# A change to a kernel

A Trainium2 kernel in raw Bass. Each change is traced through the code before it is run; then its result is given, and at the end why.

## The inputs

The reference program's inputs, by name, type and shape:

~~~text
L0_attn_a_x: float32 [4, 1024, 512]
L0_attn_a_Wqkv: float32 [512, 1536]
L0_attn_a_bqkv: float32 [1536]
L0_attn_a_Wo: float32 [512, 512]
L0_attn_a_bo: float32 [512]
L0_attn_b_W_in: float32 [5152, 512]
L0_attn_b_conv_w: float32 [4608, 1, 4]
L0_attn_b_conv_b: float32 [4608]
L0_attn_b_z_bias: float32 [512]
L0_attn_b_D: float32 [32]
L0_attn_b_W_out: float32 [512, 512]
L0_ffn_Wr: float32 [512, 8]
L0_ffn_br: float32 [8]
L0_ffn_Wd: float32 [8, 512, 16]
L0_ffn_bd: float32 [8, 16]
L0_ffn_Wu: float32 [8, 16, 512]
L0_ffn_bu: float32 [8, 512]
~~~

## The kernel

This version passes the check below. Parts that the changes do not touch are left out, as marked.

~~~python
from contextlib import ExitStack
import concourse.bass as bass
from concourse import mybir
F32 = mybir.dt.float32
F32R = mybir.dt.float32r
BF16 = mybir.dt.bfloat16
ALU = mybir.AluOpType
ACT = mybir.ActivationFunctionType
AX = mybir.AxisListType
P = 128
NB = 4
L = 1024
D = 512
TT = L // P
HALF = TT // 2
KT = D // P
HB = 512
HEADS, HS = 16, 32
GROUPS = HEADS * HS // P
SCALE = float(HS) ** -0.5
ORDER = [(0, 0), (0, 3), (0, 2), (0, 1), (1, 0), (1, 7), (1, 6), (1, 5), (1, 4), (1, 1), (1, 2), (1, 3)]
UNITS = len(ORDER)
SCORE_BANK = [2, 4, 2] + [4] * 7 + [2, 4]
BANK_FREE = [-1, 0, 1, 2, 4, 5, 6, 7, 8, 9, 3, 10]
AHEAD = [{2: (0, 1, 2, 3), 3: (4, 5), 4: (6, 7), 5: (8, 9, 10, 11), 6: (12, 13), 7: (14, 15)}] * 2
TURN_AT = 9
MAX_BANK = [0, 1, 2, 3, 0, 2, 0, 2]
MAX_FREE = [-1, -1, 0, 0, 2, 4, 5, 6]
PROJECT_AT = (4, 6, 8, 10)
def span(u):
    c, s = ORDER[u]
    t0 = max(c * HB, s * P)
    return c, s, t0, (c + 1) * HB - t0
NEG = -1.0e30
STACK = 3 * HS
E, R = 8, 16
ER = E * R
ZC = ER + E
BONUS = 3.0 * (1.0 - 1 / 1250)
NH, NS, HD = 32, 64, 16
PAIRS = NH // 2
CONV_TILES = (D + 2 * NH * NS) // P
Z_TILE = CONV_TILES
A_ROW = (CONV_TILES + KT) * P
TAPS = 4
XZ_BANK = [0, 2, 4, 2, 0, 2, 4, 2]
NC = L // P
EPS = 1e-5
WIN = 256
class Signal:
    def __init__(self, sem, per):
        self.sem, self.per = sem, per
    def wait(self, eng, n, k):
        eng.wait_ge(self.sem, n * self.per + (k + 1))
class Chain:
    def __init__(self, eng, sem, per, n):
        self.eng, self.sem, self.per, self.n, self.k = eng, sem, per, n, 0
    def done(self, ins):
        self.k += 1
        ins.then_inc(self.sem, 1)
    def wait(self):
        self.eng.wait_ge(self.sem, self.n * self.per + self.k)
    def link(self, ins):
        self.done(ins)
        self.wait()
    def end(self):
        assert self.k == self.per, (self.sem, self.k, self.per)
def bc(ap, axis, n):
    a = ap.unsqueeze(axis)
    s = list(a.shape)
    s[axis] = n
    return a.broadcast_to(s)
def hybrid_layer(nc, x, Wqkv, bqkv, Wo, bo, W_in, conv_w, conv_b, z_bias, Dskip, W_out,
                 Wr, br, Wd, bd, Wu, bu, out):
    with ExitStack() as ctx:
        def sb(name, shape, dt=F32, at=ctx):
            return at.enter_context(nc.sbuf_tensor(name, shape, dt))
        def sem(name):
            return ctx.enter_context(nc.semaphore(name))
        def signal(name, per):
            return Signal(sem(name), per)
        in_dram = nc.dram_tensor("in_t", (CONV_TILES + KT, P, KT * P), F32, kind="Internal").ap()
        wout_dram = nc.dram_tensor("wout_t", (P, KT * D), F32, kind="Internal").ap()
        X = sb("X", [P, TT, D])
# ... lines 85 to 99 left out
        after = sb("after", [P, P], F32R)
        onesr = sb("onesr", [P, P], F32R)
        ones = sb("ones", [P, P])
        before = sb("before", [P, E, E])
# ... lines 104 to 122 left out
        ps = ctx.enter_context(nc.psum_tensor("ps", [P, 8, HB], F32))
# ... lines 124 to 159 left out
        w_add = signal("w_add", TT)
# ... lines 161 to 182 left out
        g_exp = signal("g_exp", 2)
# ... lines 184 to 187 left out
        u_add = signal("u_add", TT)
        al_pe = signal("al_pe", TT)
        al_dve = signal("al_dve", TT)
# ... lines 191 to 242 left out
        SIGNALS_OF = {
# ... lines 244 to 251 left out
        def start(eng, name):
            for s in SIGNALS_OF[name]:
                eng.sem_inc(s.sem, 1)
        def barrier(eng, b):
            eng.sem_inc(s_tick, 1)
            eng.drain().then_inc(s_bar, 1)
            eng.wait_ge(s_bar, b * 5 + 10)
            eng.sem_inc(s_tick, 1)
        def first_barrier(eng):
            eng.drain().then_inc(s_bar, 1)
            eng.wait_ge(s_bar, 5)
            eng.sem_inc(s_tick, 1)
# ... lines 264 to 271 left out
        with ExitStack() as c:
            V = sb("V", [P, TT, D], at=c)
            VG = sb("VG", [P, TT, P], at=c)
            OT = sb("OT", [P, GROUPS, L], at=c)
# ... lines 276 to 279 left out
            QS = [sb(f"QS{i}", [STACK + 1, 2, L], F32R, at=c) for i in range(2)]
            KS = [sb(f"KS{i}", [STACK + 1, 2, L], F32R, at=c) for i in range(2)]
            EV = [[sb(f"EV{w}{i}", [P, L], F32R, at=c) for i in range(2)] for w in range(2)]
            PR = sb("PR", [P, 2, 2, HB], at=c)
            mneg = sb("mneg", [P, 2, TT], at=c)
            mrow = sb("mrow", [2 * TT, P], F32R, at=c)
            OS = sb("OS", [P, HB], at=c)
# ... lines 287 to 290 left out
            ge_ = sb("ge_", [P, TT, E], at=c)
            gex = sb("gex", [P, TT, E], at=c)
# ... lines 293 to 305 left out
        with ExitStack() as c:
# ... lines 307 to 314 left out
            CD = sb("CD", [P, NC, 2, P], at=c)
# ... lines 316 to 318 left out
            BT = sb("BT", [P, NC, P], at=c)
            LM = sb("LM", [P, 4, HB], at=c)
# ... lines 321 to 323 left out
            XP = sb("XP", [P, NC, 2, 2, HD], at=c)
# ... lines 325 to 331 left out
            SB_ = sb("SB", [P, NC, 2, HD], at=c)
# ... lines 333 to 342 left out
        LOADS = 50
        def stack(eng, hf, which=(0, 1)):
            for hh in range(2):
                j = 2 * hf + hh
                for w in which:
                    for r, part in enumerate(((0, 1, 0), (0, 0, 1))[w]):
                        eng.dma_start((QS, KS)[w][hf][r * HS:(r + 1) * HS, hh, :].bitcast(F32),
                                      EV[w][part][j * HS:(j + 1) * HS, :].bitcast(F32)).then_inc(s_stack[hf][hh], 16)
        @block.sync
        def _(sp):
            def load(dst, src, s=s_load):
                sp.dma_start(dst, src, allow_slow_non_contiguous=True).then_inc(s, 16)
            sp.sem_inc(s_ysave, 64)
            def load_rows(n, par):
                sp.dma_start(rows[:, par, :, :], W_in[bass.ds(n * D, D), :].rearrange("(r p) d -> p r d", p=P)
                             ).then_inc(s_pre_in[par], 16)
# ... lines 359 to 384 left out
            def group_weights(g):
                for w in range(2):
                    sp.dma_start(win_raw[:, 0, w, 1],
                                 Wqkv[:, bass.ds(g * P + w * D, P)].rearrange("(k p) n -> p k n", p=P)).then_inc(s_qkw, 16)
            def first_weights():
                sp.dma_start(wv_raw[:, 1], Wqkv[:, 2 * D:3 * D].rearrange("(k p) n -> p k n", p=P)).then_inc(s_wv, 16)
                group_weights(0)
# ... lines 392 to 402 left out
            with sp.Fori(0, NB) as b:
# ... lines 404 to 410 left out
                def maxima(g, hf):
                    m_act.wait(sp, b * 8 + g * 2 + hf, 1)
                    sp.dma_start(QS[hf][STACK:STACK + 1, :, :].bitcast(F32), mrow[:, :].bitcast(F32)).then_inc(s_mrow[hf], 16)
# ... lines 414 to 431 left out
                def xz_weights(t):
                    r = (0 if t % 2 else Z_TILE) + t // 2
                    sp.dma_start(win_raw[:, t % 2, 0, 1].rearrange("p k n -> p (k n)"), in_dram[r]).then_inc(s_xz[t % 2], 16)
                def pair_weights(j, par, w):
                    sp.dma_start(win_raw[:, par, w, 1].rearrange("p k n -> p (k n)"),
                                 in_dram[bass.ds(j + (KT + w * PAIRS), 1)].rearrange("a p f -> p (a f)")).then_inc(s_bc[par], 16)
# ... lines 438 to 449 left out
                def save_y(j, q):
                    if q == 0:
                        gate.wait(sp, b, m_)
                        sp.sem_inc(s_tick, 1)
                    y_dve.wait(sp, b * PAIRS + j, 1)
                    for c4 in range(4):
                        sp.dma_start(yt[q * 32:(q + 1) * 32, :].rearrange("p (a c l) -> p a c l", a=2, c=4)[:, :, c4, :],
                                     y1[c4 * 32:(c4 + 1) * 32, :, :]).then_inc(s_ysave, 16)
# ... lines 458 to 476 left out
                for t in range(TT):
                    u_add.wait(sp, b * 2 + 1, t + 1)
                    sp.dma_start(out[bass.ds(b, 1), t * P:(t + 1) * P, :].rearrange("a p d -> p (a d)"), X[:, t, :]
                                 ).then_inc(s_out[t], 16)
# ... lines 481 to 485 left out
        def _(pe):
# ... lines 487 to 512 left out
            def three(dst, hi_l, lo_l, hi_r, lo_r, first, last):
                pe.matmul(dst, hi_l, hi_r, start=first, stop=False)
                pe.matmul(dst, hi_l, lo_r, start=False, stop=False)
                return pe.matmul(dst, lo_l, hi_r, start=False, stop=last)
            def turn(n, t):
                ln_xh.wait(pe, n, t + 1)
                if t >= 2:
                    ln_lo.wait(pe, n, t - 1)
                for k in range(KT):
                    i = pe.transpose(ps[:, t % 2, k * P:(k + 1) * P], xh[:, t % 2, k * P:(k + 1) * P], ident[:, :])
                i.then_inc(ln_tp.sem, 1)
            def by_tile(n, product):
                for t in range(TT + 1):
                    if t < TT:
                        turn(n, t)
                    if t >= 1:
                        ln_lo.wait(pe, n, t)
                        product(t - 1, slice((t - 1) * P, t * P))
            def experts(n, f):
                def logits(t, tok):
                    if t >= 2:
                        z_dve.wait(pe, f, t - 1)
                    for k in range(KT):
                        i = three(ps[:, 2 + t % 2, 0:WIN], uh[:, k, tok], ul[:, k, tok],
                                  wdr[:, k, 0:WIN], wdr[:, k, ZC:ZC + WIN], k == 0, k == KT - 1)
                    i.then_inc(z_pe.sem, 1)
                by_tile(n, logits)
                for t in range(TT + 1):
                    if t < TT:
                        if t % HALF == 0:
                            g_w.wait(pe, f, t // HALF + 1)
                        if t >= 2:
                            t_act.wait(pe, f, t - 1)
                        pe.transpose(ps[:, t % 2, 0:P], hg[:, t, :], ident[:, :])
                        pe.transpose(ps[0:3 * E, t % 2, P:2 * P], w3[:, t, :].bitcast(F32), ident[:, :]).then_inc(t_pe.sem, 1)
                    if t >= 1:
                        q = t - 1
                        t_act.wait(pe, f, q + 1)
                        if q >= 4:
                            u_add.wait(pe, f, q - 3)
                        pe.matmul(ps[:, 4 + q % 4, :], hgT[:, q % 2, :], wu[:, :], start=True, stop=False)
                        pe.matmul(ps[:, 4 + q % 4, :], w3T[:, q % 2, :], bu3[:, :], start=False, stop=True).then_inc(u_pe.sem, 1)
            def row_product(product, n, ready_before, ready):
                def part(t, k):
                    return product(ps[:, t % 4, :], k, t * P, k == 0, k == KT - 1)
# ... lines 558 to 564 left out
                for t in range(4, TT):
                    w_add.wait(pe, n, t - 3)
                    for k in range(KT):
                        i = part(t, k)
                    i.then_inc(w_pe.sem, 1)
                w_add.wait(pe, n, TT - 2)
            with pe.Fori(0, NB) as b:
                def values(t, tok):
                    if t == 0:
                        wv_lo.wait(pe, b, 1)
                    if t >= 2:
                        v_done.wait(pe, b, t - 1)
                    for k in range(KT):
                        i = three(ps[:, 2 + t % 2, :], uh[:, k, tok], ul[:, k, tok], wv[:, 0, k, :], wv[:, 1, k, :],
                                  k == 0, k == KT - 1)
                    i.then_inc(v_pe.sem, 1)
                by_tile(b * 4, values)
                def project(g, ch, first=False):
                    w, c = ch // 2, ch % 2
                    if ch == 0:
                        qkw_lo.wait(pe, b * 4 + g, 1)
                    elif not first:
                        pj_lo.wait(pe, b * 4 + g, ch)
                    cols = slice(c * HB, (c + 1) * HB)
                    for k in range(KT):
                        i = three(ps[:, 4 + ch if first else 7, :], win[:, 0, w, 0, k, :], win[:, 0, w, 1, k, :],
                                  uh[:, k, cols], ul[:, k, cols], k == 0, k == KT - 1)
                    i.then_inc(pj.sem, 1)
# ... lines 593 to 609 left out
                def turn_maxima(p):
                    a_max.wait(pe, p, 16)
                    pe.transpose(ps[0:2 * TT, 0, 0:P], mneg[:, :, :].rearrange("p h t -> p (h t)"), ident[:, :]).then_inc(m_pe.sem, 1)
                def scores_b(p, slot, occ, u):
                    c, s, t0, n = span(u)
                    if u == 0:
                        pe.wait_ge(s_mrow[slot], occ * 16 + 16)
                    ex.wait(pe, p, BANK_FREE[u])
                    diag = s * P >= c * HB
                    for hh in range(2):
                        i = pe.matmul(ps[:, SCORE_BANK[u] + hh, 0:n], KS[slot][:, hh, s * P:(s + 1) * P],
                                      QS[slot][:, hh, t0:t0 + n], start=True, stop=not diag)
                        if diag:
                            i = pe.matmul(ps[:, SCORE_BANK[u] + hh, 0:P], identb[:, :], mask_st[:, :], start=False, stop=True)
                    i.then_inc(st_pe.sem, 1)
# ... lines 625 to 671 left out
                row_product(lambda dst, k, t0, first, end:
                            pe.matmul(dst, OT[:, k, t0:t0 + P], wo[:, k, :], start=first, stop=end),
                            b * 2, lambda: o_scaled.wait(pe, b * 8 + 5, 2), lambda: o_scaled.wait(pe, b * 8 + 7, 2))
                experts(b * 4 + 1, b * 2)
                def decay_logits(t, tok):
                    if t >= 2:
                        al_dve.wait(pe, b, t - 1)
                    for k in range(KT):
                        i = three(ps[:, 2 + t % 2, 0:WIN], uh[:, k, tok], ul[:, k, tok],
                                  waw[:, k, 0:WIN], waw[:, k, NH:NH + WIN], k == 0, k == KT - 1)
                    i.then_inc(al_pe.sem, 1)
                by_tile(b * 4 + 2, decay_logits)
                def decays():
                    a_dve.wait(pe, b, 1)
                    for at, lhs in ((0, after), (WIN, onesr)):
                        for part, src in enumerate((ah, al)):
                            i = pe.matmul(ps[:, 6, at:at + NC * NH], lhs[:, :], src[:, :, :].rearrange("p c h -> p (c h)"),
                                          start=(part == 0), stop=(part == 1))
                    i.then_inc(dc_pe.sem, 1)
                def turn_x(t):
                    xz_dve.wait(pe, b, 2 * t + 2)
                    if t >= 1:
                        xt_act.wait(pe, b, t)
                    else:
                        dc_act.wait(pe, b, 1)
                    for c in range(NC):
                        i = pe.transpose(ps[:, 6 + c // 4, (c % 4) * P:(c % 4 + 1) * P],
                                         xT[:, t, c * P:(c + 1) * P], ident[:, :])
                    i.then_inc(xt_pe.sem, 1)
                for t in range(2 * KT):
                    xzw_lo.wait(pe, b, t + 1)
                    if t >= 3 and t != 2:
                        xz_dve.wait(pe, b, t - 1 if t % 2 else t - 3)
                    for c in range(2):
                        for k in range(KT):
                            i = three(ps[:, XZ_BANK[t] + c, :], win[:, t % 2, 0, 0, k, :], win[:, t % 2, 0, 1, k, :],
                                      uh[:, k, c * HB:(c + 1) * HB], ul[:, k, c * HB:(c + 1) * HB], k == 0, k == KT - 1)
                    i.then_inc(xz_pe.sem, 1)
                    if t == 0:
                        decays()
                    elif t % 2 == 0:
                        turn_x(t // 2 - 1)
                def project_half(n, occ, par, w, c, first=False):
                    if w == 0 and c == 0:
                        bcw_lo.wait(pe, n, 1)
                    if c == 0 and not first:
                        bc_dve.wait(pe, n - 1, w + 1)
                    for k in range(KT):
                        i = three(ps[:, 2 * w + c, :], win[:, par, w, 0, k, :], win[:, par, w, 1, k, :],
                                  uh[:, k, c * HB:(c + 1) * HB], ul[:, k, c * HB:(c + 1) * HB],
                                  k == 0, k == KT - 1)
                    if c:
                        i.then_inc(bc_pe.sem, 1)
                def quarter(c):
                    return slice((c % 4) * 32, (c % 4 + 1) * 32), slice((c // 4) * P, (c // 4 + 1) * P)
                def mix(n, par, ahead):
                    def project_ahead(w, c):
                        if ahead is not None:
                            project_half(n + 1, ahead, 1 - par, w, c)
                    def segment(q):
                        seg_pool.wait(pe, n, q + 1)
                        if q == 1:
                            ed_act.wait(pe, n, 1)
                        if q >= 2:
                            seg_act.wait(pe, n, q - 1)
                        for part, src in enumerate((segh, segl)):
                            i = pe.matmul(ps[:, 4 + 3 * (q % 2), :], after[:, :],
                                          src[:, q % 2, :], start=(part == 0), stop=(part == 1))
                        i.then_inc(seg_pe.sem, 1)
                    def inner(q):
                        if q == 0:
                            cd_act.wait(pe, n, 1)
                        if q == 1:
                            dt_act.wait(pe, n, 1)
                        if q >= 2:
                            m_dve.wait(pe, n, q - 1)
                        for c in (2 * q, 2 * q + 1):
                            i = pe.matmul(ps[:, 5 + q % 2, (c % 2) * WIN:(c % 2 + 1) * WIN], Bt[:, par, c * P:(c + 1) * P],
                                          CD[:, c, :, :].rearrange("p h t -> p (h t)"), start=True, stop=True)
                        i.then_inc(g_pe.sem, 1)
# ... lines 752 to 810 left out
                wout_lo.wait(pe, b, 1)
                row_product(lambda dst, k, t0, first, end:
                            three(dst, gh[:, k, t0:t0 + P], gl[:, k, t0:t0 + P], woh[:, k, :], wol[:, k, :], first, end),
                            b * 2 + 1, lambda: gate.wait(pe, b, KT - 1), lambda: gate.wait(pe, b, KT))
                experts(b * 4 + 3, b * 2 + 1)
                barrier(pe, b)
        @block.scalar
        def _(act):
# ... lines 819 to 824 left out
                    for r in range(2):
                        act.wait_ge(s_pre_pe, n * KT + (KT + 1 + r + 1))
                        act.copy(tiles[:, par, r, :], ps[:, par * KT + r, :]).then_inc(s_pre_ca, 1)
            act.wait_ge(s_load, 16 * LOADS)
            act.copy(bu3[:, :], buf[:, :]).then_inc(s_pre_small, 1)
            act.copy(wdr[:, :, 0:ZC], wdf[:, :, :]).then_inc(s_pre_small, 1)
            for k in range(KT):
                act.wait_ge(s_pre_tr, k + 1)
                act.copy(wo[:, k, :], ps[:, k, :]).then_inc(s_pre_act, 1)
            act.wait_ge(s_pre_tr, KT + 1)
            act.copy(waw[:, :, 0:NH], ps[:, 4, 0:KT * NH].rearrange("p (k n) -> p k n", k=KT)).then_inc(s_pre_small, 1)
            first_barrier(act)
            def turn(n):
                for t in range(TT):
                    ln_tp.wait(act, n, t + 1)
                    act.copy(uh[:, :, t * P:(t + 1) * P],
                             ps[:, t % 2, :].rearrange("p (k n) -> p k n", k=KT)).then_inc(ln_hi.sem, 1)
            def experts(n, f):
                turn(n)
                for h in range(2):
                    g_in.wait(act, f, h + 1)
                    act.activation(gex[:, h * HALF:(h + 1) * HALF, :], ge_[:, h * HALF:(h + 1) * HALF, :], ACT.Exp).then_inc(g_exp.sem, 1)
                for t in range(TT):
                    t_pe.wait(act, f, t + 1)
                    if t >= 2:
                        u_pe.wait(act, f, t - 1)
                    act.copy(hgT[:, t % 2, :], ps[:, t % 2, 0:P])
                    act.copy(w3T[:, t % 2, :], ps[0:3 * E, t % 2, P:2 * P]).then_inc(t_act.sem, 1)
            def group_hi(n):
                act.wait_ge(s_qkw, n * 32 + 32)
                act.copy(win[:, 0, :, 0], win_raw[:, 0, :, 1]).then_inc(qkw_hi.sem, 1)
            def wout_split():
                act.wait_ge(s_wout, b * 16 + 16)
                act.copy(woh[:, :, :], wout_raw).then_inc(wout_hi.sem, 1)
            def pair_hi(n, par, occ):
                act.wait_ge(s_bc[par], occ * 32 + 32)
                act.copy(win[:, par, :, 0], win_raw[:, par, :, 1]).then_inc(bcw_hi.sem, 1)
            with act.Fori(0, NB) as b:
# ... lines 863 to 865 left out
                group_hi(b * 4)
                turn(b * 4)
                def project_hi(g, ch, first):
                    w, c = ch // 2, ch % 2
                    if ch == 0 and not first:
                        for i in range(2):
                            for hh in range(2):
                                act.wait_ge(s_stack[i][hh], (b * 4 + g) * 96)
                    pj.wait(act, b * 4 + g, ch + 1)
                    act.sem_inc(s_tick, 1)
                    act.activation(EV[w][0][:, c * HB:(c + 1) * HB], ps[:, 4 + ch if first else 7, :], ACT.Identity,
                                   bias=bqk[:, w * GROUPS:w * GROUPS + 1] if first else
                                   bqk[:, bass.ds(g + w * GROUPS, 1)]).then_inc(pj_hi.sem, 1)
                def maxima(p, prev_slot, prev_occ):
                    m_pe.wait(act, p, 1)
                    if prev_slot is not None:
                        act.wait_ge(s_mrow[prev_slot], prev_occ * 16 + 16)
                    act.copy(mrow[:, :], ps[0:2 * TT, 0, 0:P]).then_inc(m_act.sem, 1)
# ... lines 884 to 888 left out
                for last in (False, True):
                    with (act.Fori(0, GROUPS - 1) if not last else ExitStack()) as i_:
                        g = GROUPS - 1 if last else i_
                        for hf in range(2):
                            p = b * 8 + g * 2 + hf
                            for u in range(UNITS):
                                n = span(u)[3]
                                st_pe.wait(act, p, u + 1)
                                act.activation(PR[:, u % 2, :, 0:n], ps[:, SCORE_BANK[u]:SCORE_BANK[u] + 2, 0:n], ACT.Exp, scale=SCALE).then_inc(ex.sem, 1)
                                if u == TURN_AT and not (last and hf):
                                    maxima(p + 1, hf, b * 4 + g)
# ... lines 900 to 904 left out
                def xz_hi(t):
                    act.wait_ge(s_xz[t % 2], (b * 4 + (t // 2 + 1)) * 16)
                    act.copy(win[:, t % 2, 0, 0], win_raw[:, t % 2, 0, 1]).then_inc(xzw_hi.sem, 1)
                for t in range(2):
                    xz_hi(t)
                turn(b * 4 + 2)
                al_dve.wait(act, b, TT)
                act.activation(a_abs[:, :, :], a_raw[:, :, :], ACT.Abs).then_inc(sp_act.sem, 1)
                sp_act.wait(act, b, 1)
                act.activation(a_abs[:, :, :], a_abs[:, :, :], ACT.Exp, scale=-1.0).then_inc(sp_act.sem, 1)
                sp_act.wait(act, b, 2)
                act.activation(a_abs[:, :, :], a_abs[:, :, :], ACT.Ln, bias=1.0).then_inc(sp_act.sem, 1)
                def wide(bank):
                    return ps[:, bank:bank + 2, :].rearrange("p a c -> p (a c)")
                def tokens_of_x(m):
                    xt_pe.wait(act, b, m + 1)
                    act.copy(Xtok[:, :, m * P:(m + 1) * P],
                             wide(6).rearrange("p (c n) -> p c n", c=NC)).then_inc(xt_act.sem, 1)
                for t in range(2 * KT):
                    m = t // 2
                    xz_pe.wait(act, b, t + 1)
                    if t % 2:
                        act.activation(xT[:, m, :], wide(XZ_BANK[t]), ACT.Identity, scale=conv[:, m, TAPS - 1:TAPS],
                                       bias=conv[:, m, TAPS:TAPS + 1]).then_inc(xz_act.sem, 1)
                    else:
                        if t >= 2:
                            xz_dve.wait(act, b, t - 1)
                        act.activation(etmp, wide(XZ_BANK[t]), ACT.Exp, scale=-1.0, bias=nzb[:, m:m + 1]).then_inc(s_ze, 1)
                        act.wait_ge(s_ze, b * KT + (m + 1))
                        act.activation(etmp, etmp, ACT.Identity, bias=1.0).then_inc(xz_act.sem, 1)
                    if t == 0:
                        dc_pe.wait(act, b, 1)
                        act.activation(dec[:, :, :].rearrange("p c h -> p (c h)"), ps[:, 6, 0:NC * NH], ACT.Exp)
                        act.activation(etot[:, :, :].rearrange("p c h -> p (c h)"), ps[:, 6, WIN:WIN + NC * NH], ACT.Exp).then_inc(dc_act.sem, 1)
                    elif t % 2 == 0:
                        tokens_of_x(m - 1)
                    if t + 2 < 2 * KT:
                        xz_hi(t + 2)
                    elif t % 2 == 0:
                        pair_hi(b * PAIRS, 0, b * 8)
                def tap(n, par, w):
                    if w == 0:
                        cp_pool.wait(act, n, 1)
                    bc_pe.wait(act, n, w + 1)
                    act.activation((Bt, Ct)[w][:, par, :], wide(2 * w), ACT.Identity, scale=cpt[:, par, w, TAPS - 1:TAPS],
                                   bias=cpt[:, par, w, TAPS:TAPS + 1]).then_inc(bc_act.sem, 1)
                def mix(n, par, ahead, later):
# ... lines 952 to 954 left out
                    ed_pe.wait(act, n, 1)
                    act.activation(edec[:, :, :].rearrange("p a t -> p (a t)"), ps[:, 7, 0:2 * P], ACT.Exp).then_inc(ed_act.sem, 1)
                    bc_dve.wait(act, n, 2)
                    for h in range(2):
# ... lines 959 to 965 left out
                    def segment(q):
                        seg_pe.wait(act, n, q + 1)
                        act.activation(LM[:, q, :], ps[:, 4 + 3 * (q % 2), :], ACT.Exp).then_inc(seg_act.sem, 1)
                    segment(0)
                    segment(1)
# ... lines 971 to 997 left out
        def _(dve):
# ... lines 999 to 1017 left out
            first_barrier(dve)
            def tile_stats(n, t):
                dve.bn_stats(stats[:, t, :], X[:, t, :]).then_inc(s_stats, 1)
                if t % HALF == HALF - 1:
                    h = t // HALF
                    dve.wait_ge(s_stats, n * TT + (t + 1))
                    dve.sem_inc(s_tick, 1)
                    for q in range(h * HALF, (h + 1) * HALF):
                        i = dve.bn_aggr(mv[:, q, :], stats[:, q, :])
                    i.then_inc(s_aggr, 1)
                    dve.wait_ge(s_aggr, n * 2 + (h + 1))
                    dve.tensor_scalar(veps[:, h * HALF:(h + 1) * HALF],
                                      mv[:, h * HALF:(h + 1) * HALF, 1:2].rearrange("p t o -> p (t o)"),
                                      EPS, None, ALU.add).then_inc(ln_var.sem, 1)
            def lo(n, t):
                ln_hi.wait(dve, n, t + 1)
                tok = slice(t * P, (t + 1) * P)
                dve.tensor_tensor(ul[:, :, tok], ps[:, t % 2, :].rearrange("p (k n) -> p k n", k=KT),
                                  uh[:, :, tok].bitcast(F32), ALU.subtract).then_inc(ln_lo.sem, 1)
            def center(n, t):
                if t % HALF == 0:
                    ln_rstd.wait(dve, n, t // HALF + 1)
                if t >= 2:
                    ln_tp.wait(dve, n, t - 1)
                dve.tensor_scalar(xh[:, t % 2, :], X[:, t, :], mv[:, t, 0:1], rstd[:, t:t + 1],
                                  ALU.subtract, ALU.mult).then_inc(ln_xh.sem, 1)
            def first_tiles(n):
                for t in range(2):
                    center(n, t)
            def by_tile(n, take):
                for t in range(TT):
                    if 1 <= t < TT - 1:
                        center(n, t + 1)
                    lo(n, t)
                    if t >= 1:
                        take(t - 1)
            def add_tiles(n, product, added, bank, stats_of):
                for t in range(TT):
                    product.wait(dve, n, t + 1)
                    dve.tensor_tensor(X[:, t, :], ps[:, bank + t % 4, :], X[:, t, :], ALU.add).then_inc(added.sem, 1)
                    if stats_of is not None and t >= 1:
                        added.wait(dve, n, t)
                        tile_stats(stats_of, t - 1)
                        if t == HALF + 1:
                            first_tiles(stats_of)
                if stats_of is not None:
                    added.wait(dve, n, TT)
                    tile_stats(stats_of, TT - 1)
            def experts(n, f, stats_of):
                ch = Chain(dve, s_gates, 26, f)
                def logits(t):
                    z_pe.wait(dve, f, t + 1)
                    dve.tensor_tensor(zf[:, t, :], ps[:, 2 + t % 2, 0:ZC], bz[:, :], ALU.add).then_inc(z_dve.sem, 1)
                def gate_weights(h):
                    ts = slice(h * HALF, (h + 1) * HALF)
                    z_dve.wait(dve, f, (h + 1) * HALF)
                    lg = zf[:, ts, ER:ZC]
                    ch.link(dve.tensor_reduce(gmx[:, ts], lg, AX.X, ALU.max))
                    dve.tensor_tensor(ge_[:, ts, :], lg, bc(gmx[:, ts], 2, E), ALU.subtract).then_inc(g_in.sem, 1)
                    g_exp.wait(dve, f, h + 1)
                    ch.link(dve.tensor_reduce(gsum[:, ts], gex[:, ts, :], AX.X, ALU.add))
                    ch.link(dve.reciprocal(gr[:, ts], gsum[:, ts]))
                    ch.link(dve.tensor_tensor(gates[:, ts, :], gex[:, ts, :], bc(gr[:, ts], 2, E), ALU.mult))
                    ch.link(dve.tensor_tensor(gt[:, ts, :, :], bc(gates[:, ts, :], 2, E), bc(gates[:, ts, :], 3, E), ALU.subtract))
                    ch.link(dve.scalar_tensor_tensor(gq[:, ts, :, :], gt[:, ts, :, :], 0.0, bc(before[:, :, :], 1, HALF), ALU.is_ge, ALU.mult))
                    ch.link(dve.scalar_tensor_tensor(gq2[:, ts, :, :], gt[:, ts, :, :], 0.0, gq[:, ts, :, :], ALU.is_gt, ALU.max))
                    ch.link(dve.tensor_reduce(rank[:, ts, :], gq2[:, ts, :, :], AX.X, ALU.add))
                    ch.link(dve.scalar_tensor_tensor(selg[:, ts, :], rank[:, ts, :], 2.0, gates[:, ts, :], ALU.is_lt, ALU.mult))
                    ch.link(dve.tensor_reduce(gsum[:, ts], selg[:, ts, :], AX.X, ALU.add))
                    ch.link(dve.reciprocal(gr[:, ts], gsum[:, ts]))
                    ch.link(dve.tensor_tensor(wexp[:, ts, :], selg[:, ts, :], bc(gr[:, ts], 2, E), ALU.mult))
                    dve.tensor_copy(w3[:, ts, 2 * E:3 * E], wexp[:, ts, :])
                    ch.link(dve.tensor_copy(w3[:, ts, 0:E], wexp[:, ts, :]))
                    dve.tensor_tensor(w3[:, ts, E:2 * E], wexp[:, ts, :], w3[:, ts, 0:E].bitcast(F32), ALU.subtract)
                    for t in range(h * HALF, (h + 1) * HALF):
                        i = dve.scalar_tensor_tensor(hg[:, t, :].rearrange("p (e r) -> p e r", e=E),
                                                     zf[:, t, 0:ER].rearrange("p (e r) -> p e r", e=E), 0.0,
                                                     bc(wexp[:, t, :], 2, R), ALU.max, ALU.mult)
                    i.then_inc(g_w.sem, 1)
                by_tile(n, lambda t: logits(t) if t < TT - 2 else None)
                gate_weights(0)
                logits(TT - 2)
                logits(TT - 1)
                gate_weights(1)
                ch.end()
                add_tiles(f, u_pe, u_add, 4, stats_of)
            def wide(bank):
                return ps[:, bank:bank + 2, :].rearrange("p a c -> p (a c)")
            def pair_lo(n, par):
                bcw_hi.wait(dve, n, 1)
                dve.tensor_tensor(win[:, par, :, 1], win_raw[:, par, :, 1], win[:, par, :, 0].bitcast(F32),
                                  ALU.subtract).then_inc(bcw_lo.sem, 1)
            with dve.Fori(0, NB) as b:
                for par in range(2):
                    dve.wait_ge(s_pre_out[par], 5 * 16)
                def loaded_stats(t):
                    dve.wait_ge(s_x[t], b * 16 + 16)
                    tile_stats(b * 4, t)
                for t in range(HALF + 1):
                    loaded_stats(t)
                def value(t):
                    if t < 2:
                        loaded_stats(t + 6)
                    v_pe.wait(dve, b, t + 1)
                    dve.tensor_tensor(V[:, t, :], ps[:, 2 + t % 2, :], bvb[:, :], ALU.add).then_inc(v_done.sem, 1)
# ... lines 1123 to 1126 left out
                def project_lo(g, ch, first):
                    w, c = ch // 2, ch % 2
                    cols = slice(c * HB, (c + 1) * HB)
                    pj_hi.wait(dve, b * 4 + g, ch + 1)
                    dve.scalar_tensor_tensor(EV[w][1][:, cols], ps[:, 4 + ch if first else 7, :],
                                             bqk[:, w * GROUPS:w * GROUPS + 1] if first else bqk[:, bass.ds(g + w * GROUPS, 1)],
                                             EV[w][0][:, cols].bitcast(F32), ALU.add, ALU.subtract).then_inc(pj_lo.sem, 1)
                def maximum(p, t16):
                    hh, t = t16 // TT, t16 % TT
                    a_pe.wait(dve, p, t16 + 1)
                    b0 = MAX_BANK[t]
                    dve.tensor_reduce(mneg[:, hh, t:t + 1], wide(b0)[:, 0:(t + 1) * P], AX.X, ALU.max, negate=True).then_inc(a_max.sem, 1)
                def take(p, c):
                    pv.wait(dve, p, 4 if c == 0 else 12)
                    o_scaled.wait(dve, p, c)
                    dve.tensor_copy(OS[:, :], ps[:, 6, :]).then_inc(o_copied.sem, 1)
                def invert(p, hf, c, q, parts):
                    if q == 0:
                        o_copied.wait(dve, p, c + 1)
                    cols = slice(q * HB // parts, (q + 1) * HB // parts)
                    i = dve.reciprocal(rec[hf * 64:(hf + 1) * 64, cols], OS[(1 - hf) * 64:(2 - hf) * 64, cols])
                    if q == parts - 1:
                        i.then_inc(o_rec.sem, 1)
# ... lines 1150 to 1153 left out
                for last in (False, True):
                    with (dve.Fori(0, GROUPS - 1) if not last else ExitStack()) as i_:
                        g = GROUPS - 1 if last else i_
                        for hf in range(2):
                            p = b * 8 + g * 2 + hf
                            for u in range(UNITS):
                                if u == 3:
                                    take(p, 0)
                                if not (last and hf):
                                    for t16 in AHEAD[hf].get(u, ()):
                                        maximum(p + 1, t16)
                                if hf == 0 and not last and u in PROJECT_AT:
                                    project_lo(g + 1, PROJECT_AT.index(u), False)
                                if u in (8, 9):
                                    invert(p, hf, 0, u - 8, 2)
                            take(p, 1)
                            invert(p, hf, 1, 0, 1)
                dve.wait_ge(s_bias, b + 1)
                add_tiles(b * 2, w_pe, w_add, 0, b * 4 + 1)
                experts(b * 4 + 1, b * 2, b * 4 + 2)
                def decay_logit(t):
                    al_pe.wait(dve, b, t + 1)
                    dve.tensor_copy(a_raw[:, t, :], ps[:, 2 + t % 2, 0:NH]).then_inc(al_dve.sem, 1)
                by_tile(b * 4 + 2, decay_logit)
                decay_logit(TT - 1)
                sp_act.wait(dve, b, 3)
                dve.tensor_scalar(a_raw[:, :, :], a_raw[:, :, :], 0.0, -1.0, ALU.max, ALU.mult).then_inc(s_ma, 1)
                dve.wait_ge(s_ma, b * 3 + 1)
                dve.tensor_tensor(a_f[:, :, :], a_raw[:, :, :], a_abs[:, :, :], ALU.subtract).then_inc(s_ma, 1)
                dve.wait_ge(s_ma, b * 3 + 2)
                dve.tensor_copy(ah[:, :, :], a_f[:, :, :]).then_inc(s_ma, 1)
                dve.wait_ge(s_ma, b * 3 + 3)
                dve.tensor_tensor(al[:, :, :], a_f[:, :, :], ah[:, :, :].bitcast(F32), ALU.subtract).then_inc(a_dve.sem, 1)
                def taps(dst, src, par_of, ticks, sig):
                    for k in range(1, TAPS):
                        i = dve.scalar_tensor_tensor(dst[:, k:L], src[:, 0:L - k], par_of(TAPS - 1 - k),
                                                     dst[:, k:L], ALU.mult, ALU.add)
                        if k < TAPS - 1:
                            ticks.link(i)
                    i.then_inc(sig.sem, 1)
                ch = Chain(dve, s_xzc, 12, b)
                for t in range(2 * KT):
                    m = t // 2
                    xz_act.wait(dve, b, t + 1)
                    if t % 2:
                        taps(xT[:, m, :], wide(XZ_BANK[t]), lambda k: conv[:, m, k:k + 1], ch, xz_dve)
                    else:
                        ch.link(dve.reciprocal(etmp2, etmp))
# ... lines 1202 to 1204 left out
                def conv_pair(n, par, w):
                    ch = Chain(dve, s_bcc[w], 2, n)
                    bc_act.wait(dve, n, w + 1)
                    taps((Bt, Ct)[w][:, par, :], wide(2 * w), lambda k: cpt[:, par, w, k:k + 1], ch, bc_dve)
                    ch.end()
                def mix(n, par, ahead, later):
                    def masked(q):
                        g_pe.wait(dve, n, q + 1)
                        sel_pool.wait(dve, n, q + 1)
                        dve.tensor_tensor(LM[:, q, :], ps[:, 5 + q % 2, :], LM[:, q, :], ALU.mult).then_inc(m_dve.sem, 1)
# ... lines 1215 to 1239 left out
                def gate_tile(m, n):
                    dve.wait_ge(s_ysave, n * 64 + 128)
                    one = slice(m, m + 1) if isinstance(m, int) else bass.ds(m, 1)
                    def tile(a):
                        return a[:, one, :].rearrange("p a t -> p (a t)")
                    xm, zm = tile(xT), tile(zs)
                    at = (b * KT + m) * 3
                    dve.scalar_tensor_tensor(xm, xm, dsk[:, one], yt, ALU.mult, ALU.add).then_inc(s_gate, 1)
                    dve.wait_ge(s_gate, at + 1)
                    dve.tensor_tensor(zm, xm, zm, ALU.mult).then_inc(s_gate, 1)
                    dve.wait_ge(s_gate, at + 2)
                    dve.sem_inc(s_tick, 1)
                    dve.tensor_copy(tile(gh), zm).then_inc(s_gate, 1)
                    dve.wait_ge(s_gate, at + 3)
                    dve.tensor_tensor(tile(gl), zm, tile(gh).bitcast(F32), ALU.subtract).then_inc(gate.sem, 1)
                for last in (False, True):
                    with (dve.Fori(0, KT - 1) if not last else ExitStack()) as i_:
                        m = KT - 1 if last else i_
                        for q in range(4):
                            n = b * PAIRS + m * 4 + q
                            mix(n, q % 2, not (last and q == 3), not (last and q >= 2))
                            if last and q == 2:
                                wout_hi.wait(dve, b, 1)
                                dve.tensor_tensor(wol, wout_raw, woh[:, :, :].bitcast(F32), ALU.subtract).then_inc(wout_lo.sem, 1)
                        gate_tile(m, b * PAIRS + m * 4 + 3)
                add_tiles(b * 2 + 1, w_pe, w_add, 0, b * 4 + 3)
                experts(b * 4 + 3, b * 2 + 1, None)
                barrier(dve, b)
        @block.gpsimd
        def _(pool):
            start(pool, "gpsimd")
            fills = [(ident, 0.0), (identb, 0.0), (mask_ts, 0.0), (mask_st, 0.0), (tri, 1.0), (ones, 1.0),
                     (afterf, 1.0), (onesr, 1.0), (before, 1.0), (headof, 1.0), (halfs, -0.5)]
            for dst, value in fills:
                a = dst[tuple(slice(None) for _ in dst.shape)]
                if dst is onesr:
                    a = a.bitcast(F32)
                pool.memset(a, value).then_inc(s_mask, 1)
            pool.memset(wdr[:, :, 2 * ZC:].bitcast(F32), 0.0)
            pool.memset(waw[:, :, 2 * NH:].bitcast(F32), 0.0)
            pool.wait_ge(s_mask, len(fills))
            def select(dst, pattern, cm, base, op, fill):
                return pool.affine_select(out=dst, in_=dst, compare_op=op, fill=fill, base=base,
                                          pattern=pattern, channel_multiplier=cm)
# ... lines 1284 to 1302 left out
            def until(sig, n, k):
                sig.wait(pool, n, k)
                pool.sem_inc(s_tick, 1)
            def inverse_roots(n):
                for h in range(2):
                    until(ln_var, n, h + 1)
                    hs = slice(h * HALF, (h + 1) * HALF)
                    pool.tensor_tensor(rstd[:, hs], veps[:, hs], halfs[:, hs], ALU.pow).then_inc(ln_rstd.sem, 1)
            def lo_in_place(hi, lo, raw):
                return pool.tensor_tensor(lo, raw, hi.bitcast(F32), ALU.subtract)
            def group_lo(n):
                until(qkw_hi, n, 1)
                lo_in_place(win[:, 0, :, 0], win[:, 0, :, 1], win_raw[:, 0, :, 1]).then_inc(qkw_lo.sem, 1)
# ... lines 1316 to 1327 left out
                def values(g, hf):
                    at = g * P + hf * 64
                    pool.tensor_copy(VG[:, :, hf * 64:(hf + 1) * 64],
                                     V[:, :, at:at + 64] if isinstance(g, int) else V[:, :, bass.ds(at, 64)]
                                     ).then_inc(vg_done.sem, 1)
# ... lines 1333 to 1370 left out
                def taps_of(n, j, par):
                    pool.tensor_copy(cpt[:, par, 0, :], conv[:, bass.ds(j + KT, 1), :].rearrange("p a k -> p (a k)"))
                    pool.tensor_copy(cpt[:, par, 1, :], conv[:, bass.ds(j + KT + PAIRS, 1), :].rearrange("p a k -> p (a k)")
                                     ).then_inc(cp_pool.sem, 1)
# ... lines 1375 to 1380 left out
                    def segment(q):
                        if q >= 2:
                            until(seg_pe, n, q - 1)
                        for k, (dst, src) in enumerate(((segh, ah), (segl, al))):
                            i = pool.tensor_tensor(dst[:, q % 2, :].rearrange("p (c h t) -> p c h t", c=2, h=2),
                                                   bc(src[:, 2 * q:2 * q + 2, two].bitcast(F32), 3, P),
                                                   bc(bc(tri[:, :], 1, 2), 1, 2), ALU.mult)
                        i.then_inc(seg_pool.sem, 1)
                    def keep(q):
                        until(seg_act, n, q + 1)
                        v = LM[:, q, :].rearrange("p (c t) -> p c t", t=P)
                        pool.affine_select(out=v, in_=v, compare_op=ALU.is_ge, fill=0.0, base=0,
                                           pattern=[[0, 4], [1, P]], channel_multiplier=-1).then_inc(sel_pool.sem, 1)
# ... lines 1394 to 1425 left out
_INS = ["L0_attn_a_x", "L0_attn_a_Wqkv", "L0_attn_a_bqkv", "L0_attn_a_Wo", "L0_attn_a_bo", "L0_attn_b_W_in",
        "L0_attn_b_conv_w", "L0_attn_b_conv_b", "L0_attn_b_z_bias", "L0_attn_b_D", "L0_attn_b_W_out",
        "L0_ffn_Wr", "L0_ffn_br", "L0_ffn_Wd", "L0_ffn_bd", "L0_ffn_Wu", "L0_ffn_bu"]
def kernel(**inputs):
# ... lines 1430 to 1435 left out
    for name in _INS:
        a = _np.ascontiguousarray(inputs[name])
        arrays[f"in_{name}_dram"] = a
        args.append(nc.dram_tensor(f"in_{name}_dram", a.shape, _mybir.dt.from_np(a.dtype), kind="ExternalInput").ap())
    out = nc.dram_tensor("out_dram", (NB, L, D), _mybir.dt.float32, kind="ExternalOutput").ap()
# ... lines 1441 to 1444 left out
~~~

## The check

Each version is built for the chip and then run in the instruction-level simulator with its race detector on. The run must end, and the outputs must be finite and agree with the reference within bounds. A version can fail by a data race, a semaphore race, a deadlock, NaN or inf, wrong values, a read of memory that it has not written, or a refusal by the build. The simulator fills memory that was never written with NaN and refuses most reads of bytes that still belong to an earlier tile.

## Change 1, to the kernel above

~~~diff
--- before.py
+++ after.py
@@ -12,6 +12,8 @@
 L = 1024
 D = 512
 TT = L // P
+GATES_AT = 5
+EXP_AT = 1
 HALF = TT // 2
 KT = D // P
 HB = 512
@@ -700,6 +702,8 @@
                     i.then_inc(xt_pe.sem, 1)
                 for t in range(2 * KT):
                     xzw_lo.wait(pe, b, t + 1)
+                    if t == 1:
+                        al_dve.wait(pe, b, TT)
                     if t >= 3 and t != 2:
                         xz_dve.wait(pe, b, t - 1 if t % 2 else t - 3)
                     for c in range(2):
@@ -707,9 +711,9 @@
                             i = three(ps[:, XZ_BANK[t] + c, :], win[:, t % 2, 0, 0, k, :], win[:, t % 2, 0, 1, k, :],
                                       uh[:, k, c * HB:(c + 1) * HB], ul[:, k, c * HB:(c + 1) * HB], k == 0, k == KT - 1)
                     i.then_inc(xz_pe.sem, 1)
-                    if t == 0:
+                    if t == 1:
                         decays()
-                    elif t % 2 == 0:
+                    elif t >= 2 and t % 2 == 0:
                         turn_x(t // 2 - 1)
                 def project_half(n, occ, par, w, c, first=False):
                     if w == 0 and c == 0:
@@ -834,17 +838,22 @@
             act.wait_ge(s_pre_tr, KT + 1)
             act.copy(waw[:, :, 0:NH], ps[:, 4, 0:KT * NH].rearrange("p (k n) -> p k n", k=KT)).then_inc(s_pre_small, 1)
             first_barrier(act)
-            def turn(n):
+            def turn(n, then=None):
                 for t in range(TT):
                     ln_tp.wait(act, n, t + 1)
                     act.copy(uh[:, :, t * P:(t + 1) * P],
                              ps[:, t % 2, :].rearrange("p (k n) -> p k n", k=KT)).then_inc(ln_hi.sem, 1)
+                    if then is not None and t == GATES_AT + 1:
+                        then()
             def experts(n, f):
-                turn(n)
-                for h in range(2):
+                def exponentials(h):
+                    hs = slice(h * HALF, (h + 1) * HALF)
                     g_in.wait(act, f, h + 1)
-                    act.activation(gex[:, h * HALF:(h + 1) * HALF, :], ge_[:, h * HALF:(h + 1) * HALF, :], ACT.Exp).then_inc(g_exp.sem, 1)
+                    act.activation(gex[:, hs, :], ge_[:, hs, :], ACT.Exp).then_inc(g_exp.sem, 1)
+                turn(n, lambda: exponentials(0))
                 for t in range(TT):
+                    if t == EXP_AT:
+                        exponentials(1)
                     t_pe.wait(act, f, t + 1)
                     if t >= 2:
                         u_pe.wait(act, f, t - 1)
@@ -932,11 +941,11 @@
                         act.activation(etmp, wide(XZ_BANK[t]), ACT.Exp, scale=-1.0, bias=nzb[:, m:m + 1]).then_inc(s_ze, 1)
                         act.wait_ge(s_ze, b * KT + (m + 1))
                         act.activation(etmp, etmp, ACT.Identity, bias=1.0).then_inc(xz_act.sem, 1)
-                    if t == 0:
+                    if t == 1:
                         dc_pe.wait(act, b, 1)
                         act.activation(dec[:, :, :].rearrange("p c h -> p (c h)"), ps[:, 6, 0:NC * NH], ACT.Exp)
                         act.activation(etot[:, :, :].rearrange("p c h -> p (c h)"), ps[:, 6, WIN:WIN + NC * NH], ACT.Exp).then_inc(dc_act.sem, 1)
-                    elif t % 2 == 0:
+                    elif t >= 2 and t % 2 == 0:
                         tokens_of_x(m - 1)
                     if t + 2 < 2 * KT:
                         xz_hi(t + 2)
@@ -1044,11 +1053,14 @@
             def first_tiles(n):
                 for t in range(2):
                     center(n, t)
-            def by_tile(n, take):
+            def by_tile(n, take, last_added=None):
                 for t in range(TT):
                     if 1 <= t < TT - 1:
                         center(n, t + 1)
                     lo(n, t)
+                    if t == 0 and last_added is not None:
+                        last_added()
+                        tile_stats(n, TT - 1)
                     if t >= 1:
                         take(t - 1)
             def add_tiles(n, product, added, bank, stats_of):
@@ -1060,10 +1072,7 @@
                         tile_stats(stats_of, t - 1)
                         if t == HALF + 1:
                             first_tiles(stats_of)
-                if stats_of is not None:
-                    added.wait(dve, n, TT)
-                    tile_stats(stats_of, TT - 1)
-            def experts(n, f, stats_of):
+            def experts(n, f, stats_of, last_added):
                 ch = Chain(dve, s_gates, 26, f)
                 def logits(t):
                     z_pe.wait(dve, f, t + 1)
@@ -1094,8 +1103,12 @@
                                                      zf[:, t, 0:ER].rearrange("p (e r) -> p e r", e=E), 0.0,
                                                      bc(wexp[:, t, :], 2, R), ALU.max, ALU.mult)
                     i.then_inc(g_w.sem, 1)
-                by_tile(n, lambda t: logits(t) if t < TT - 2 else None)
-                gate_weights(0)
+                def take(t):
+                    if t < TT - 2:
+                        logits(t)
+                    if t == GATES_AT:
+                        gate_weights(0)
+                by_tile(n, take, last_added)
                 logits(TT - 2)
                 logits(TT - 1)
                 gate_weights(1)
@@ -1170,11 +1183,11 @@
                             invert(p, hf, 1, 0, 1)
                 dve.wait_ge(s_bias, b + 1)
                 add_tiles(b * 2, w_pe, w_add, 0, b * 4 + 1)
-                experts(b * 4 + 1, b * 2, b * 4 + 2)
+                experts(b * 4 + 1, b * 2, b * 4 + 2, lambda: w_add.wait(dve, b * 2, TT))
                 def decay_logit(t):
                     al_pe.wait(dve, b, t + 1)
                     dve.tensor_copy(a_raw[:, t, :], ps[:, 2 + t % 2, 0:NH]).then_inc(al_dve.sem, 1)
-                by_tile(b * 4 + 2, decay_logit)
+                by_tile(b * 4 + 2, decay_logit, lambda: u_add.wait(dve, b * 2, TT))
                 decay_logit(TT - 1)
                 sp_act.wait(dve, b, 3)
                 dve.tensor_scalar(a_raw[:, :, :], a_raw[:, :, :], 0.0, -1.0, ALU.max, ALU.mult).then_inc(s_ma, 1)
@@ -1263,7 +1276,7 @@
                                 dve.tensor_tensor(wol, wout_raw, woh[:, :, :].bitcast(F32), ALU.subtract).then_inc(wout_lo.sem, 1)
                         gate_tile(m, b * PAIRS + m * 4 + 3)
                 add_tiles(b * 2 + 1, w_pe, w_add, 0, b * 4 + 3)
-                experts(b * 4 + 3, b * 2 + 1, None)
+                experts(b * 4 + 3, b * 2 + 1, None, lambda: w_add.wait(dve, b * 2 + 1, TT))
                 barrier(dve, b)
         @block.gpsimd
         def _(pool):
~~~

### Trace

1. The diff, hunk by hunk.
 - Two constants are added: `GATES_AT = 5` and `EXP_AT = 1`.
 - PE x/z loop: `al_dve.wait(pe, b, TT)` is added before tile 1 (banks 2, 3).
 - `decays()` (bank 6, `dc_pe`) moves from t=0 to t=1. The `turn_x` condition is reworded.
 - ACT `turn` gains `then`, run after t=6. The gate exponentials (`ge_`, `gex`, `g_in`, `g_exp`) split into one inside `turn` and one before transposed tile 1.
 - ACT x/z loop: the `dec`/`etot` exponentials (`dc_pe`, `dc_act`) move from t=0 to t=1.
 - DVE: the wait for the last residual add and `tile_stats(n, 7)` move from the end of `add_tiles` into `by_tile`, after `lo(n, 0)`.
 - DVE: `gate_weights(0)` moves into `take(5)`.
 - The calls pass lambdas over `w_add` or `u_add`.

2. PE x/z loop, banks. `XZ_BANK` gives banks 0-1 for t=0, 2-3 for t=1 and 4-5 for t=2. Decay logits occupy `ps[:, 2 + t % 2, 0:WIN]`, read by DVE in `decay_logit`.
 Formerly `decays()` at t=0 waited `a_dve`, which follows every `decay_logit` on DVE. Does tile 1 now overwrite banks 2-3 under a DVE read? The added wait asks for `b*8+8`, met only when all eight copies to `a_raw` are done.
 Tile 0 uses banks 0-1, whose last readers are `lo(6)` and `lo(7)`. PE `by_tile` ends on `ln_lo.wait(pe, n, 8)`.
 Bank 6 last held an expert up-product. `decays()` still waits `a_dve`, after all the `u_add` adds. Banks 4-5 at t=2 come later still.

3. x/z loop, handshakes.
 - ACT t=0 waits `xz_pe` 1, runs the two `etmp` activations and then `xz_hi(2)`. It no longer waits `dc_pe`. `xz_hi(2)` overwrites the high half of `win` slot 0, which tile 0 read; `xz_pe` 1 covers that.
 - PE t=1 increments `xz_pe` to 2, waits `a_dve` and issues the decay matmuls.
 - ACT t=1 waits `xz_pe` 2, writes `xT[:, 0]`, increments `xz_act`, waits `dc_pe`, reads bank 6 and increments `dc_act`.
 - PE t=2 needs `xzw_lo` 3, fed from `xz_hi(2)`, then `turn_x(0)` waits `xz_dve` 2 and `dc_act` 1 before overwriting banks 6-7. ACT t=2 runs `tokens_of_x(0)`.
 Can ACT block at `dc_pe` while `a_dve` needs ACT? `a_dve` needs `sp_act` 3, and those three activations precede ACT's loop. No cycle.
 The last trip, t=6 for `turn_x(2)` and t=7 for neither, is unchanged, because `t >= 2 and t % 2 == 0` selects the same tiles as before.
 `xT[:, 0]` may now be written before `a_dve`. DVE is then working only on `a_raw`, `a_abs`, `a_f`, `ah` and `al`, which are other named tensors. Attention-scope and expert-scope buffers that might share its bytes had their use finished before `al_dve` reached 8, and `xz_pe` 2 follows that wait.

4. Moved statistics, first `experts` (n = b*4+1, w products in banks 0-3). In `add_tiles`, t=7 issues the add from bank 3 (tile 7), waits `added` 7 and runs `tile_stats(6)`. It no longer waits for 8.
 DVE then runs `lo(n, 0)`, whose `ln_hi` 1 needs PE `turn(0)`. That needs `ln_xh` 1, produced by `first_tiles` at t=5. PE writes bank 0 after `w_add.wait(pe, n, TT - 2)` = 6, so tiles 4 and 5 (banks 0, 1) have been read.
 `last_added()` then waits 8, before `bn_stats` reads `X[:, 7, :]`. No read is left without its wait.

5. Does PE write bank 2 or 3 too early, now that the wait for add 8 follows `lo(0)`? Logits tile 0 writes bank 2 after `ln_lo` 1. `lo(0)` follows DVE's wait for `added` 7, so tile 6, which used bank 2, is finished.
 Logits tile 1 writes bank 3 after `ln_lo` 2. `lo(1)` is issued after `last_added()` has returned, so tile 7's add is done. At t == 0 bank 3 is ordered by semaphores, without leaning on DVE issue order.
 The decay pass (n = b*4+2) has its u products in banks 4-7, and its logits in 2-3 do not meet them.

6. Is the second half of the statistics late for its consumer? `center(n, 4)` runs at `by_tile` t=3 and waits `ln_rstd` 2. `tile_stats(n, 7)` at t=0 increments `ln_var` to its second value for Pool's `inverse_roots`. Centers 2 and 3 at t=1 and t=2 use half 0.
 The `s_stats` order remains tiles 0..7. The indices agree: `w_add` uses b*2 and b*2+1, and `u_add` uses b*2, as the matching `add_tiles` calls do. The last `experts` passes `None` for `stats_of`, and `by_tile` for b*4 keeps the default, with its stats in `value`.

7. `gate_weights(0)` in `take(5)`. DVE at t=6 issues `center(7)`, `lo(6)`, `logits(5)` and then the gates.
 - `lo(6)` needs `ln_hi` 7, incremented by ACT's copy at t=6, which precedes `then()`.
 - `logits(5)` needs `z_pe` 6. PE at t=6 does `turn(6)`, `ln_lo` 6 and product 5, whose `z_dve` wait of 4 was met by `logits(3)` at DVE t=4.
 - The gates then increment `g_in` to 1, ACT returns `g_exp` 1 and DVE finishes.
 - ACT t=7 waits `ln_tp` 8; PE `turn(7)` needs `ln_xh` 8, from `center(7)`, already issued.
 Every wait has its producer ahead of it on the other queue. The `z_dve` wait of 4 covers the `zf` rows 0..3 that half 0 reads. Thirteen `ch.link` calls per half still make 26 for `ch.end()`.

8. `exponentials(1)` before ACT tile 1. It waits `g_in` 2, from `gate_weights(1)` after logits 6 and 7. PE finished all logits before any transpose, so DVE does not depend on `t_act` there.
 PE transposes 0..3 need `g_w` 1, and tile 4 needs `g_w` 2. PE may sit at `t_act` 2 meanwhile; ACT releases it after the exponential. Does an early `g_w` 1 let the transpose into bank 0 collide with `lo`? PE has waited `ln_lo` 8 first.
 `ge_` and `gex` halves are disjoint and keep the `g_in`/`g_exp` handshake. Their earlier write in the last `experts` still follows the row product, whose `gate` waits close the mixing phase.

9. Left out: kernel, mix, row_product, scores_a and weigh in part, with the SP and Pool orders around the x/z weights. No printed line ties them to the moved waits in reverse. New operands are existing slices, so their legality does not change.

10. Weighing: no cycle, unordered bank or missing producer was found. The riskiest access is the logits write to bank 3 while tile 7's add may be reading it; `last_added()` before `lo(1)`, with PE's `ln_lo.wait(pe, n, t)` at t=2, closes it. The forecast is a pass, with the omitted lines as the remaining doubt.

Verdict before the run: it passes the check (chance of passing: 86 in 100).

### Result

The version passed the check.

## Why change 1 passed

A near version deadlocked:

~~~text
DeadlockException: Deadlock detected!
simulate(): machine quiescent with 7 timeline(s) still parked — deadlock:
  Core 0: PE waits for DVE, DVE waits for ACT, ACT waits for PE.
  The program has branches, so an instruction said to be still to come may never run.
  Core 0: PE is stuck at I-2246 (EventSemaphore, just before kernel.py:523): ln_xh (Sem145) is 15 and must be >= 16. DVE I-4933 (TensorScalarPtr, kernel.py:1043) adds 1 on each pass of its loop, and DVE is stuck in that loop at I-5595; 31 more instructions would add to it.
[cut]
~~~

From that version to this one:

~~~diff
--- before.py
+++ after.py
@@ -13,5 +13,6 @@
 D = 512
 TT = L // P
-GATES_AT = 3
+GATES_AT = 5
+EXP_AT = 1
 HALF = TT // 2
 KT = D // P
@@ -702,4 +703,6 @@
                 for t in range(2 * KT):
                     xzw_lo.wait(pe, b, t + 1)
+                    if t == 1:
+                        al_dve.wait(pe, b, TT)
                     if t >= 3 and t != 2:
                         xz_dve.wait(pe, b, t - 1 if t % 2 else t - 3)
@@ -836,15 +839,20 @@
             act.copy(waw[:, :, 0:NH], ps[:, 4, 0:KT * NH].rearrange("p (k n) -> p k n", k=KT)).then_inc(s_pre_small, 1)
             first_barrier(act)
-            def turn(n):
+            def turn(n, then=None):
                 for t in range(TT):
                     ln_tp.wait(act, n, t + 1)
                     act.copy(uh[:, :, t * P:(t + 1) * P],
                              ps[:, t % 2, :].rearrange("p (k n) -> p k n", k=KT)).then_inc(ln_hi.sem, 1)
+                    if then is not None and t == GATES_AT + 1:
+                        then()
             def experts(n, f):
-                turn(n)
-                for h in range(2):
+                def exponentials(h):
+                    hs = slice(h * HALF, (h + 1) * HALF)
                     g_in.wait(act, f, h + 1)
-                    act.activation(gex[:, h * HALF:(h + 1) * HALF, :], ge_[:, h * HALF:(h + 1) * HALF, :], ACT.Exp).then_inc(g_exp.sem, 1)
+                    act.activation(gex[:, hs, :], ge_[:, hs, :], ACT.Exp).then_inc(g_exp.sem, 1)
+                turn(n, lambda: exponentials(0))
                 for t in range(TT):
+                    if t == EXP_AT:
+                        exponentials(1)
                     t_pe.wait(act, f, t + 1)
                     if t >= 2:
@@ -1102,6 +1110,4 @@
                         gate_weights(0)
                 by_tile(n, take, last_added)
-                if GATES_AT is None:
-                    gate_weights(0)
                 logits(TT - 2)
                 logits(TT - 1)
~~~

The easiest place to break is `gate_weights(0)` inside DVE's `by_tile`. It waits for `g_exp`, which ACT supplies only when it reaches that exponential. If ACT must first copy a tile whose `center` DVE has not issued, it needs PE's `turn`, and PE needs that `center`.

The near run shows this. The first `center` calls and trips t=1 to 4 give tiles 0 to 5. With `GATES_AT = 3`, DVE entered the gates at t=4. Since `Signal.wait` asks for `n * self.per + (k + 1)`, PE's value 16 with n=1 means tile 6, and 15 is six centers done. The message names DVE as waiting for ACT and ACT for PE; these are likely `g_exp` and `ln_tp` for tile 6, because ACT had to finish `turn(n)` first.

Here `GATES_AT = 5` puts the gates at t=6, after `center(7)`, and `if then is not None and t == GATES_AT + 1:` lets ACT serve them after copying tile 6. No wait then needs a later center. The rule, that each queue runs its waits in program order so a wait must not precede its own producer's cause, comes from the code and the message.

The near version also lacked `al_dve.wait(pe, b, TT)` with `decays()` at t=1, so banks 2 and 3 were unguarded. Its run stopped earlier; that race was not run.

On a chip. No chip run of this version is shown, and a pass in the simulator leaves that open.

The trace in hindsight. Step 7 decided it: it follows `center(7)`, `lo(6)`, the gates and ACT's exponential in order, and so closes the near version's cycle; step 8 does the same for the second exponential.

Step 2 is false in "The added wait asks for `b*8+8`": `Signal.wait` adds one, so the wait asks for `b*8+9`. The conclusion stands if the signal begins at one, as `eng.sem_inc(s.sem, 1)` in `start` suggests; the message's `ln_xh` count fits that offset.

Step 9 rested on left-out lines; the pass settles that doubt for the simulator only.

To carry over. When a step with a cross-engine handshake is moved into a pipelined loop, check that the engine that answers can reach its answer using only work the waiting engine has already issued.
